# A change to a kernel

A Trainium2 kernel in raw Bass. Each change is traced through the code before it is run; then its result is given, and at the end why.

## The inputs

From the reference program:

~~~python
kernel_name = 'mk_perceiver_d1_seqx_r4_b5f116'
~~~

The reference program's inputs, by name, type and shape:

~~~text
x: float32 [2, 256, 256]
ctx_1024: float32 [2, 4096, 256]
mask_1x1xSxS2_bk0: bool [1, 1, 256, 4096]
L0_xattn_wq: float32 [256, 256]
L0_xattn_wk: float32 [256, 256]
L0_xattn_wv: float32 [256, 256]
L0_xattn_wo: float32 [256, 256]
L0_attn_Wq: float32 [256, 256]
L0_attn_bq: float32 [256]
L0_attn_Wk: float32 [256, 256]
L0_attn_bk: float32 [256]
L0_attn_Wv: float32 [256, 256]
L0_attn_bv: float32 [256]
L0_ffn_gate_w: float32 [256, 8]
L0_ffn_gate_up_w: float32 [8, 256, 1024]
L0_ffn_down_w: float32 [8, 512, 256]
~~~

## The kernel

This version passes the check below. Parts that the changes do not touch are left out, as marked.

~~~python
from contextlib import ExitStack
import concourse.bass as bass
from concourse import mybir
F32 = mybir.dt.float32
F32R = mybir.dt.float32r
BF16 = mybir.dt.bfloat16
I32 = mybir.dt.int32
U8 = mybir.dt.uint8
ALU = mybir.AluOpType
ACT = mybir.ActivationFunctionType
AX = mybir.AxisListType.X
P = 128
B, Q, E, S = 2, 256, 256, 4096
H, D = 16, 16
NH = B * H
T = B * Q // P
KIN = E // P
CK = 512
NC = S // CK
KT = S // P
UNITS = 8
UK = S // UNITS
UT = UK // P
PAIRS = NH // 2
PAIR_STEPS = 2 * UNITS
STEPS = PAIRS * PAIR_STEPS
GROUP = 16
NE, F = 8, 512
FT = F // P
PARTS = 2
MAX_ROW = 2 * D
ROWS = 3 * D + 2
GROUP_ROWS = 64
LEAD_B = 5
LEAD_A = LEAD_B + PAIR_STEPS + 7
PE_UNITS = (1, 3, 5, 7)
POOL_UNITS = (0, 2, 4, 6)
PE_SLICE, POOL_SLICE = (len(units) * UT * Q // NC for units in (PE_UNITS, POOL_UNITS))
HALVES = 5
HALF_STEPS = PAIR_STEPS // 2
HALF_KEYS = S // 2
QSLOTS = 4
PROBS = 6
RING = 3
BIG = 3.0e38
EPS = 1e-5
def unit_of(step):
    return step % PAIR_STEPS // 2
def head_of(step):
    return 2 * (step // PAIR_STEPS) + step % 2
def pool_units(step):
    return sum(unit_of(g) in POOL_UNITS for g in range(step + 1))
def rows_due(step):
    pair, last = divmod(step + LEAD_B + 1, PAIR_STEPS)
    return pair if last == 0 and 0 <= pair < PAIRS else None
def fold_due(step):
    pair = step // PAIR_STEPS - 1
    return pair if step % PAIR_STEPS == 1 and pair >= 0 else None
def ring_order():
    order = []
    for s in range(-LEAD_A, STEPS):
        if rows_due(s) is not None:
            order.append(("rows", rows_due(s), 0))
        if fold_due(s) is not None:
            order.append(("fold", fold_due(s), 0))
        if 0 <= s + LEAD_B < STEPS:
            order += [("scores", s + LEAD_B, 0), ("scores", s + LEAD_B, 1)]
    return order + [("fold", PAIRS - 1, 0)]
JOBS = ring_order()
TURN = {job: r for r, job in enumerate(JOBS)}
def perceiver_block(nc, x, ctx_in, mask_q, mask_k, wq, wk, wv, wo, sq, bq, sk, bk, sv, bv, gate_w, up_w, down_w, out):
    k_parts = nc.dram_tensor("k_parts", (PARTS, NH, D, S), F32, kind="Internal").ap()
    q_parts = nc.dram_tensor("q_parts", (PARTS, NH, D, Q), F32, kind="Internal").ap()
    with ExitStack() as ctx:
        def sb(name, shape, dt=F32):
            return ctx.enter_context(nc.sbuf_tensor(name, shape, dt))
        def sem(name):
            return ctx.enter_context(nc.semaphore(name))
        V = sb("V", [P, NH, KT, D + 1])
        qst = sb("qst", [P, QSLOTS, Q], F32R)
# ... lines 81 to 85 left out
        O = sb("O", [P, NH, Q // P, D + 1])
# ... lines 87 to 108 left out
        with ExitStack() as phase:
            def of_phase(name, shape, dt=F32):
                return phase.enter_context(nc.sbuf_tensor(name, shape, dt))
# ... lines 112 to 116 left out
            kp = of_phase("kp", [P, 2, 2, PARTS, CK], F32R)
            qp = of_phase("qp", [P, PARTS, KIN, B * Q], F32R)
        with ExitStack() as phase:
            def of_phase(name, shape, dt=F32):
                return phase.enter_context(nc.sbuf_tensor(name, shape, dt))
            kst_late = of_phase("kst_late", [P, HALVES - 1, HALF_KEYS], F32R)
            probs = of_phase("probs", [P, PROBS, UT * Q])
            kst_first = of_phase("kst_first", [P, HALF_KEYS], F32R)
            mask_bias = of_phase("mask_bias", [P, Q // P, S], BF16)
            mask_turned = of_phase("mask_turned", [P, len(PE_UNITS), UT, Q], BF16)
            mask_int = of_phase("mask_int", [P, len(POOL_UNITS), UT, Q], I32)
        def kst(half):
            slot = half % HALVES
            return kst_first[:, :] if slot == 0 else kst_late[:, slot - 1, :]
        with ExitStack() as phase:
            def of_phase(name, shape, dt=F32):
                return phase.enter_context(nc.sbuf_tensor(name, shape, dt))
# ... lines 134 to 141 left out
        V_flat = V[:].rearrange("p h k d -> p (h k d)")
        half = H * KT * (D + 1)
        w_raw = V_flat[:, half:half + 2 * KIN * E].rearrange("p (w a n) -> p w a n", w=2, a=KIN)
        raw_q = V_flat[:, half + 2560:half + 4608].bitcast(U8).rearrange("p (t k) -> p t k", t=Q // P)
        raw_k = V_flat[:, half + 4608:half + 6656].bitcast(U8).rearrange("p (k q) -> p k q", k=KT)
        raw_k_flat = V_flat[:, half + 4608:half + 6656].bitcast(U8)
        mask_turned_flat, mask_int_flat = (m[:].rearrange("p u k q -> p (u k q)") for m in (mask_turned, mask_int))
        oT = w_q[:].rearrange("p a n -> p (a n)")
        unused = xn[:].bitcast(BF16).rearrange("p t e -> p (t e)")
        up_sb = V_flat[:, 0:2 * KIN * 2 * F].rearrange("p (s a n) -> p s a n", s=2, a=KIN)
        down_sb = V_flat[:, 4096:4096 + 2 * FT * E].rearrange("p (s a n) -> p s a n", s=2, a=FT)
        self_w = V_flat[:, 6144:6144 + 3 * KIN * E].rearrange("p (w a n) -> p w a n", w=3, a=KIN)
        at = half
# ... lines 155 to 164 left out
        ps_a = ctx.enter_context(nc.psum_tensor("ps_a", [P, 2, 1024], F32))
        ring = ctx.enter_context(nc.psum_tensor("ring", [P, RING, 512], F32))
        ps_v = ctx.enter_context(nc.psum_tensor("ps_v", [P, 512], F32))
        BANK = [ps_a[:, 0, 0:512], ps_a[:, 0, 512:1024], ps_a[:, 1, 0:512], ps_a[:, 1, 512:1024],
# ... lines 169 to 171 left out
        mask_q_in, mask_k_in, self_in, out_done = (sem(n) for n in ("mask_q_in", "mask_k_in", "self_in", "out_done"))
# ... lines 173 to 184 left out
        masks_ready = sem("masks_ready")
        k_ps, kh_ready, v_ps = (sem(n) for n in ("k_ps", "kh_ready", "v_ps"))
        w_high_ready, w_split = (sem(n) for n in ("w_high_ready", "w_split"))
        ctx_high_ready, ctx_split = (sem(n) for n in ("ctx_high_ready", "ctx_split"))
        kl_ready = [sem(f"kl_ready{e}") for e in range(2)]
        v_stored = [sem(f"v_stored{j}") for j in range(2)]
        q_ps, q_high, q_split = sem("q_ps"), sem("q_high"), sem("q_split")
        a_ps, a_max, max_ready, neg_high, neg_ready = (sem(n) for n in (
            "a_ps", "a_max", "max_ready", "neg_high", "neg_ready"))
        ring_full, ring_done, pool_masked, pv_done, oT_ready = (sem(n) for n in (
            "ring_full", "ring_done", "pool_masked", "pv_done", "oT_ready"))
        attn_ready, aT_ps, aT_ready, wo_ps = (sem(n) for n in ("attn_ready", "aT_ps", "aT_ready", "wo_ps"))
        qk2_ps, qk2_ready, v2_ps, v2_ready = (sem(n) for n in ("qk2_ps", "qk2_ready", "v2_ps", "v2_ready"))
        s2_ps, s2_ready, p2_ready = (sem(n) for n in ("s2_ps", "s2_ready", "p2_ready"))
        p2T_ps, p2T_ready, o2_ps = (sem(n) for n in ("p2T_ps", "p2T_ready", "o2_ps"))
        gate_ps, gate_sub, gate_exp = sem("gate_ps"), sem("gate_sub"), sem("gate_exp")
        xnT_high_ready, xnT_split = sem("xnT_high_ready"), sem("xnT_split")
# ... lines 202 to 205 left out
        block = ctx.enter_context(nc.Block())
        def all_chunks(eng, chunk, after_first, after_q, before_last=lambda: None):
            with eng.Fori(0, NC // 2) as i:
                for c in range(2):
                    chunk(c, i)
            after_first()
            for c in range(NC, NC + 2):
                chunk(c, 0)
            after_q()
            with eng.Fori(0, NC // 2 - 2) as i:
                for c in range(NC + 2, NC + 4):
                    chunk(c, i)
            before_last()
            for c in range(2 * NC - 2, 2 * NC):
                chunk(c, 0)
        def projected(t):
            return BANK[t][:, E:2 * E] if t < T // 2 else BANK[4 + t][:, 0:E]
        @block.sync
        def _(sp):
# ... lines 225 to 231 left out
            sp.dma_start(xs[:], x.rearrange("(t p) e -> p t e", p=P)).then_inc(x_in, 16)
            sp.dma_start(raw_k, mask_k).then_inc(mask_k_in, 16)
            sp.dma_start(raw_q, mask_q.rearrange("(t p) k -> p t k", p=P)).then_inc(mask_q_in, 16)
            sp.dma_start(w_q[:], wq).then_inc(wq_in, 16)
# ... lines 236 to 240 left out
            def serve_chunk(c, i):
                b, j = c // NC, c % 2
                if c < 2 * NC - 2:
                    sp.wait_ge(ctx_split, i * 2 + (c + 1))
                    sp.dma_start(ctx_raw[:, j], ctx_in[i * 2 + (c + 2)]).then_inc(ctx_in_s[j], 16)
                for e in range(2):
                    sp.wait_ge(kl_ready[e], i * 2 + (c + 2))
                    rows = k_parts[:, b * H + e * 8:b * H + e * 8 + 8].rearrange("a h d k -> (h d) a k")
                    keys = bass.ds(i * (2 * CK) + (c % NC) * CK, CK)
                    sp.dma_start(rows[:, :, keys], kp[:, j, e].bitcast(F32)).then_inc(k_out[b][j], 16)
            def load_keys(half):
                pair, at = half // 2, half % 2 * HALF_KEYS
                for side in range(2):
                    n, base = 2 * pair + side, GROUP_ROWS * side
                    keys = slice(at, at + HALF_KEYS)
                    sp.dma_start(kst(half)[base:base + 2 * D, :].bitcast(F32),
                                 k_parts[0:2, n, :, keys]).then_inc(stack_in[half % HALVES], 16)
                    sp.dma_start(kst(half)[base + MAX_ROW + 2:base + ROWS, :].bitcast(F32),
                                 k_parts[0, n, :, keys]).then_inc(stack_in[half % HALVES], 16)
            def load_queries(pair):
                slot = pair % QSLOTS
                for side in range(2):
                    n, base = 2 * pair + side, GROUP_ROWS * side
                    sp.dma_start(qst[base:base + 2 * D, slot, :].bitcast(F32),
                                 q_parts[0:1, n].broadcast_to([2, D, Q])).then_inc(q_in[slot], 16)
                    sp.dma_start(qst[base + MAX_ROW + 2:base + ROWS, slot, :].bitcast(F32),
                                 q_parts[1, n]).then_inc(q_in[slot], 16)
            def serve_q():
                for e in range(KIN):
                    sp.wait_ge(q_split, e + 1)
                    for a in range(PARTS):
                        to = q_parts[a].rearrange("(b h) d q -> (h d) b q", b=B)[e * P:(e + 1) * P]
                        sp.dma_start(to, qp[:, a, e, :].bitcast(F32).rearrange("p (b q) -> p b q", b=B)).then_inc(q_out, 16)
            def load_first():
                sp.wait_ge(q_out, 16 * PARTS * KIN)
                for j in range(2):
                    sp.wait_ge(k_out[0][j], 16 * NC + 1)
                sp.wait_ge(max_rows_clear, 1)
                for pair in range(QSLOTS):
                    load_queries(pair)
                load_keys(0)
# ... lines 282 to 287 left out
            def load_up(e, s):
                sp.dma_start(up_sb[:, s], up_w[e]).then_inc(up_in[s], 16)
            def load_down(e, s):
                sp.dma_start(down_sb[:, s], down_w[e].rearrange("(a p) n -> p a n", p=P)).then_inc(down_in[s], 16)
# ... lines 292 to 315 left out
        def _(pool):
# ... lines 317 to 323 left out
            def rstds(n):
                pool.wait_ge(var_ready, n + 1)
                pool.tensor_tensor(rstd[:], var_eps[:], neg_half[:], ALU.pow).then_inc(rstd_ready, 1)
            pool.wait_ge(consts, 1)
            for side in range(2):
                rows = slice(GROUP_ROWS * side + MAX_ROW, GROUP_ROWS * side + MAX_ROW + 2)
                pool.memset(kst_first[rows, :].bitcast(F32), 1.0).then_inc(ones_set, 1)
                pool.memset(qst[rows, :, :].bitcast(F32), 0.0).then_inc(pool_consts, 1)
            pool.wait_ge(pool_consts, 6)
            pool.sem_inc(max_rows_clear, 1)
# ... lines 334 to 339 left out
            pool.affine_select(out=group_bias[:], in_=group_bias[:], compare_op=ALU.is_ge, fill=-BIG, base=0,
                               pattern=[[-GROUP, P // GROUP], [0, GROUP]], channel_multiplier=1).then_inc(pool_consts, 1)
            pool.wait_ge(pool_consts, 11)
            pool.affine_select(out=group_bias[:], in_=group_bias[:], compare_op=ALU.is_ge, fill=-BIG, base=GROUP - 1,
                               pattern=[[GROUP, P // GROUP], [0, GROUP]], channel_multiplier=-1).then_inc(consts, 1)
            pool.wait_ge(consts, 3)
            pool.wait_ge(masks_ready, 3 * NC)
            pool.wait_ge(w_split, 2)
            pool.memset(V[:, H:NH, :, D:D + 1], 1.0).then_inc(v_ones, 1)
            pool.wait_ge(v_ones, 2)
            pool.wait_ge(v_ps, 2 * B * NC)
            for j in range(2):
                pool.wait_ge(k_out[1][j], 16 * NC + 1)
            for slot in range(1, HALVES):
                for side in range(2):
                    rows = slice(GROUP_ROWS * side + MAX_ROW, GROUP_ROWS * side + MAX_ROW + 2)
                    pool.memset(kst(slot)[rows, :].bitcast(F32), 1.0).then_inc(ones_set, 1)
            pool.wait_ge(ones_set, 2 * HALVES)
            def mask_unit(g):
                pool.wait_ge(ring_done, TURN["scores", g, 1] + 1)
                tile = probs[:, g % PROBS, :]
                keep = mask_int[:, POOL_UNITS.index(unit_of(g))].rearrange("p k q -> p (k q)")
                pool.tensor_tensor(tile.bitcast(I32), tile.bitcast(I32), keep, ALU.mult).then_inc(pool_masked, 1)
            def split_max(pair):
                pool.wait_ge(max_ready, pair + 1)
                heads = neg_max[:, 2 * pair:2 * pair + 2, :].rearrange("p n t -> p (n t)")
                high, low = neg_parts[:, pair % 2, :, 0], neg_parts[:, pair % 2, :, 1]
                pool.tensor_copy(high.bitcast(F32R), heads).then_inc(neg_high, 1)
                pool.wait_ge(neg_high, pair + 1)
                pool.tensor_tensor(low.bitcast(F32R), heads, high, ALU.subtract).then_inc(neg_ready, 1)
            def clear_max_rows(pair):
                pool.wait_ge(ring_full, TURN["scores", PAIR_STEPS * (pair + 1) - 1, 1] + 1)
                pool.wait_ge(pool_masked, pool_units(PAIR_STEPS * (pair + 1) + 1))
                for side in range(2):
                    rows = slice(GROUP_ROWS * side + MAX_ROW, GROUP_ROWS * side + MAX_ROW + 2)
                    pool.memset(qst[rows, pair % QSLOTS, :].bitcast(F32), 0.0).then_inc(max_rows_clear, 1)
                pool.wait_ge(max_rows_clear, 2 * pair + 3)
            split_max(0)
            for g in range(STEPS):
                pair, i = divmod(g, PAIR_STEPS)
                if unit_of(g) in POOL_UNITS:
                    mask_unit(g)
                if i == 1 and 1 <= pair <= PAIRS - QSLOTS:
                    clear_max_rows(pair - 1)
                if i == 9 and pair + 1 < PAIRS:
                    split_max(pair + 1)
            rstds(1)
            def low_weights(base, e):
                s = e % 2
                pool.wait_ge(up_high_ready, base + (e + 1))
                pool.tensor_tensor(up_low[:, s], up_sb[:, s], up_high[:, s].bitcast(F32),
                                   ALU.subtract).then_inc(up_split, 1)
                pool.wait_ge(down_high_ready, base + (e + 1))
                pool.tensor_tensor(down_low[:, s], down_sb[:, s], down_high[:, s].bitcast(F32),
                                   ALU.subtract).then_inc(down_split, 1)
# ... lines 395 to 401 left out
        def _(act):
            act.wait_ge(consts, 1)
            act.activation(ident_bf[:], ident[:], ACT.Copy).then_inc(consts, 1)
            def high_chunk(c, i):
                j = c % 2
                act.wait_ge(ctx_in_s[j], i * 16 + 16 * (c // 2 + 1))
                act.activation(ctx_high[:, j], ctx_raw[:, j], ACT.Copy).then_inc(ctx_high_ready, 1)
            def split_k(c, i):
                b, j = c // NC, c % 2
                if c in (NC, NC + 1):
                    act.wait_ge(k_out[0][j], 16 * NC + 1)
                else:
                    act.wait_ge(k_out[b][j], i * 32 + (32 * (c % NC // 2) + 1))
                for e in range(2):
                    act.wait_ge(k_ps, i * 4 + (2 * c + e + 1))
                    act.activation(kp[:, j, e, 0, :], BANK[e], ACT.Copy).then_inc(kh_ready, 1)
                if b == 0:
                    act.wait_ge(mask_k_in, 16)
                    at = i * (2 * POOL_SLICE) + c * POOL_SLICE
                    part = bass.ds(at, POOL_SLICE)
                    raw = bass.ds(at + len(PE_UNITS) * UT * Q, POOL_SLICE)
                    act.activation(mask_int_flat[:, part], raw_k_flat[:, raw], ACT.Copy).then_inc(masks_ready, 1)
                if c < 2 * NC - 2:
                    act.wait_ge(v_ps, i * 4 + 2 * (c + 1))
                    high_chunk(c + 2, i)
            for w, arrived in enumerate((wk_in, wv_in)):
                act.wait_ge(arrived, 16)
                act.activation(w_high[:, w], w_raw[:, w], ACT.Copy).then_inc(w_high_ready, 1)
                high_chunk(w, 0)
            def turn_x():
                for k in range(T // 2):
                    act.wait_ge(xnT_ps, 2 * (k + 1))
                    act.activation(xnT[:, :, k * 2 * P:(k + 1) * 2 * P].rearrange("p a (t q) -> p t a q", t=2),
                                   BANK[6 + k].rearrange("p (t a q) -> p t a q", t=2, a=KIN), ACT.Copy).then_inc(xnT_ready, 2)
            def high_q():
                for e in range(KIN):
                    act.wait_ge(q_ps, e + 1)
                    act.activation(qp[:, 0, e, :], BANK[6 + e], ACT.Copy, scale=float(D) ** -0.5).then_inc(q_high, 1)
            all_chunks(act, split_k, turn_x, high_q)
            def copy_xnT(n):
                for t in range(T):
                    act.wait_ge(xnT_ps, T * n + t + 1)
                    act.activation(xnT[:, :, t * P:(t + 1) * P],
                                   BANK[t][:, 0:E].rearrange("p (a q) -> p a q", a=KIN), ACT.Copy).then_inc(xnT_ready, 1)
            def copy_aT(first, last):
                for t in range(first, last):
                    act.wait_ge(aT_ps, t + 1)
                    act.activation(aT[:, t, :], BANK[t][:, 0:E], ACT.Copy).then_inc(aT_ready, 1)
            def exp_half(g, c):
                act.wait_ge(ring_full, TURN["scores", g, c] + 1)
                if c == 0 and g >= PROBS:
                    act.wait_ge(pv_done, g - PROBS + 1)
                act.activation(probs[:, g % PROBS, c * 512:(c + 1) * 512], ring[:, TURN["scores", g, c] % RING, :],
                               ACT.Exp).then_inc(ring_done, 1)
            def copy_rows(pair):
                turn = TURN["rows", pair, 0]
                act.wait_ge(ring_full, turn + 1)
                for side in range(2):
                    rows = slice(GROUP_ROWS * side + MAX_ROW, GROUP_ROWS * side + MAX_ROW + 2)
                    ins = act.activation(qst[rows, pair % QSLOTS, :], ring[rows, turn % RING, 0:Q], ACT.Copy)
                ins.then_inc(ring_done, 1)
            def copy_oT(pair):
                act.wait_ge(pv_done, PAIR_STEPS * (pair + 1))
                act.activation(oT[:], ps_v[:, :], ACT.Copy).then_inc(oT_ready, 1)
            def store_o(pair):
                turn = TURN["fold", pair, 0]
                act.wait_ge(ring_full, turn + 1)
                act.activation(O[:, 2 * pair:2 * pair + 2, :, :].rearrange("p n t d -> p (n t d)"),
                               ring[:, turn % RING, 0:4 * (D + 1)], ACT.Copy).then_inc(ring_done, 1)
# ... lines 471 to 486 left out
            def high_up(base, e):
                s = e % 2
                act.wait_ge(up_in[s], base * 8 + 16 * (e // 2 + 1))
                if e >= 2:
                    act.wait_ge(up_ps, base * FT + FT * (e - 1))
                act.activation(up_high[:, s], up_sb[:, s], ACT.Copy).then_inc(up_high_ready, 1)
            def high_down(base, e):
                s = e % 2
                act.wait_ge(down_in[s], base * 8 + 16 * (e // 2 + 1))
                if e >= 2:
                    act.wait_ge(down_ps, base * T + T * (e - 1))
                act.activation(down_high[:, s], down_sb[:, s], ACT.Copy).then_inc(down_high_ready, 1)
# ... lines 499 to 527 left out
            def gates(base, e):
                for f in range(FT):
                    act.wait_ge(up_ps, base * FT + (FT * e + f + 1))
                    act.activation(silu[:, f % 2, :], BANK[2 * (f % 2)], ACT.Silu).then_inc(silu_ready, 1)
                    act.wait_ge(hid_ready, base * FT + (FT * e + f + 1))
                    act.activation(hid_high[:, e % 2, f, :], hid[:, f % 2, :], ACT.Copy).then_inc(hid_high_ready, 1)
# ... lines 534 to 541 left out
        def _(dve):
            count = [0]
            def link(ins):
                count[0] += 1
                ins.then_inc(dve_own, 1)
                dve.wait_ge(dve_own, count[0])
            def mark(ins):
                count[0] += 1
                ins.then_inc(dve_own, 1)
# ... lines 551 to 564 left out
            def layer_norm(n):
                dve.wait_ge(dve_own, count[0])
                dve.tensor_scalar(var_eps[:], mean_var[:, :, 1], EPS, None, ALU.add).then_inc(var_ready, 1)
                dve.wait_ge(rstd_ready, n + 1)
                for t in range(T):
                    dve.tensor_scalar(xn[:, t, :], xs[:, t, :], mean_var[:, t, 0:1], rstd[:, t:t + 1],
                                      ALU.subtract, ALU.mult).then_inc(xn_ready, 1)
            for j in range(2):
                dve.sem_inc(v_stored[j], 1)
# ... lines 574 to 576 left out
            def low_chunk(c, i):
                dve.wait_ge(ctx_high_ready, i * 2 + (c + 1))
                dve.tensor_tensor(ctx_low[:, c % 2], ctx_raw[:, c % 2], ctx_high[:, c % 2].bitcast(F32),
                                  ALU.subtract).then_inc(ctx_split, 1)
            def store_kv(c, i):
# ... lines 582 to 589 left out
                    dve.tensor_copy(to, BANK[2 + 2 * j + v].rearrange("p (k h d) -> p h k d", k=2, h=H)
                                    ).then_inc(v_stored[j], 1)
                if c < 2 * NC - 2:
                    low_chunk(c + 2, i)
                if b == 0:
                    dve.wait_ge(mask_k_in, 16)
                    part = bass.ds(i * (2 * PE_SLICE) + c * PE_SLICE, PE_SLICE)
                    dve.tensor_scalar(mask_turned_flat[:, part], raw_k_flat[:, part], BIG, -BIG, ALU.mult,
                                      ALU.add).then_inc(masks_ready, 1)
                    dve.wait_ge(mask_q_in, 16)
                    keys = bass.ds(i * (2 * CK) + c * CK, CK)
                    dve.tensor_scalar(mask_bias[:, :, keys], raw_q[:, :, keys], BIG, -BIG, ALU.mult,
                                      ALU.add).then_inc(masks_ready, 1)
            for w in range(2):
                dve.wait_ge(w_high_ready, w + 1)
# ... lines 605 to 609 left out
            layer_norm(0)
            def split_q():
                for e in range(KIN):
                    dve.wait_ge(q_high, e + 1)
                    dve.scalar_tensor_tensor(qp[:, 1, e, :], BANK[6 + e], float(D) ** -0.5,
                                             qp[:, 0, e, :].bitcast(F32), ALU.mult, ALU.subtract).then_inc(q_split, 1)
            all_chunks(dve, store_kv, lambda: dve.wait_ge(masks_ready, 3 * NC), split_q)
            for n in range(NE):
                ins = dve.memset(rank[:, n:n + 1], float(NE - n))
            mark(ins)
            mark(dve.memset(ones_row[:], 1.0))
            dve.wait_ge(v_stored[1], B * NC + 1)
            dve.memset(ps_v[:, :], 0.0).then_inc(pv_clear, 1)
            def maxima(a):
                t, keys = a % PAIR_STEPS // 2 % 2, a % PAIR_STEPS // 4
                pair, side = a // PAIR_STEPS, a % 2
                dve.wait_ge(a_ps, a + 1)
                dve.tensor_tensor_reduce(unused[:, a % 2 * 1024:(a % 2 + 1) * 1024], ps_a[:, a % 2, :],
                                         mask_bias[:, t, keys * 1024:(keys + 1) * 1024],
                                         1.0, -BIG, ALU.add, ALU.max,
                                         unit_max[:, pair % 2, 2 * side + t, keys:keys + 1]).then_inc(a_max, 1)
            def negate_max(pair):
                dve.wait_ge(a_max, PAIR_STEPS * (pair + 1))
                dve.tensor_reduce(neg_max[:, 2 * pair:2 * pair + 2, :].rearrange("p n t -> p (n t)"),
                                  unit_max[:, pair % 2], AX, ALU.max, negate=True).then_inc(max_ready, 1)
            def normalise(b):
                heads = slice(b * H, (b + 1) * H)
                kept = any_kept[:, heads, :]
                link(dve.tensor_scalar(kept, neg_max[:, heads, :], 1e38, None, ALU.is_lt))
                dve.wait_ge(ring_done, TURN["fold", (b + 1) * H // 2 - 1, 0] + 1)
                link(dve.tensor_tensor(norm[:, heads, :], O[:, heads, :, D], kept, ALU.mult))
                link(dve.reciprocal(norm[:, heads, :], norm[:, heads, :]))
                link(dve.tensor_tensor(norm[:, heads, :], norm[:, heads, :], kept, ALU.mult))
                for t in range(2):
                    dve.tensor_tensor(attn[:, 2 * b + t, :].rearrange("p (h d) -> p h d", h=H),
                                      O[:, heads, t, 0:D], norm[:, heads, t:t + 1].broadcast_to([P, H, D]),
                                      ALU.mult).then_inc(attn_ready, 1)
            def add_attention(t):
                dve.wait_ge(wo_ps, t + 1)
                return dve.tensor_tensor(xs[:, t, :], xs[:, t, :], projected(t), ALU.add)
            for a in range(STEPS):
                maxima(a)
                if a % PAIR_STEPS == PAIR_STEPS - 1:
                    negate_max(a // PAIR_STEPS)
            dve.wait_ge(max_ready, PAIRS)
            normalise(0)
            normalise(1)
            tile_stats(0, T, add_attention)
            layer_norm(1)
            def copy_values(tiles):
                for t in tiles:
                    dve.wait_ge(v2_ps, t + 1)
                    dve.tensor_copy(v2[:, t, :], BANK[t][:, 0:E]).then_inc(v2_ready, 1)
# ... lines 663 to 673 left out
            def add_self_attention(t):
                dve.wait_ge(o2_ps, t + 1)
                return dve.scalar_tensor_tensor(xs[:, t, :], BANK[4 + t][:, 256:512], tk[:, 3, t:t + 1], xs[:, t, :],
                                                ALU.mult, ALU.add)
# ... lines 678 to 684 left out
            def wide(col):
                return col.rearrange("p (t o) -> p t o", o=1).broadcast_to([P, T, NE])
# ... lines 687 to 691 left out
            def softmax():
                dve.wait_ge(gate_exp, 1)
                link(dve.tensor_reduce(tk[:, 5, :], lg[:, 1], AX, ALU.add))
                link(dve.reciprocal(tk[:, 5, :], tk[:, 5, :]))
                link(dve.tensor_tensor(lg[:, 2], lg[:, 1], wide(tk[:, 5, :]), ALU.mult))
            def pick(values, best, chosen):
                link(dve.tensor_reduce(tk[:, best, :], values, AX, ALU.max))
                link(dve.tensor_tensor(lg[:, 3], values, wide(tk[:, best, :]), ALU.is_equal))
                link(dve.tensor_tensor(lg[:, 3], lg[:, 3], ranks, ALU.mult))
                link(dve.tensor_reduce(tk[:, 4, :], lg[:, 3], AX, ALU.max))
                link(dve.tensor_tensor(chosen, lg[:, 3], wide(tk[:, 4, :]), ALU.is_equal))
            def pick_first():
                pick(lg[:, 2], 6, lg[:, 4])
                link(dve.scalar_tensor_tensor(lg[:, 5], lg[:, 4], -2.0, lg[:, 2], ALU.mult, ALU.add))
            def expert_weights():
                link(dve.tensor_tensor(tk[:, 5, :], tk[:, 6, :], tk[:, 7, :], ALU.add))
                link(dve.reciprocal(tk[:, 5, :], tk[:, 5, :]))
                link(dve.tensor_tensor(lg[:, 4], lg[:, 4], lg[:, 6], ALU.add))
                link(dve.tensor_tensor(lg[:, 4], lg[:, 4], lg[:, 2], ALU.mult))
                link(dve.tensor_tensor(wgt[:].rearrange("p n t -> p t n"), lg[:, 4], wide(tk[:, 5, :]), ALU.mult))
            def hidden(base, e, beside=()):
                for f in range(FT):
                    dve.wait_ge(silu_ready, base * FT + (FT * e + f + 1))
                    dve.tensor_tensor(hid[:, f % 2, :], silu[:, f % 2, :], BANK[2 * (f % 2) + 1],
                                      ALU.mult).then_inc(hid_ready, 1)
                    dve.wait_ge(hid_high_ready, base * FT + (FT * e + f + 1))
                    dve.tensor_tensor(hid_low[:, e % 2, f, :], hid[:, f % 2, :], hid_high[:, e % 2, f, :].bitcast(F32),
                                      ALU.subtract).then_inc(hid_split, 1)
                    if beside:
                        beside[f]()
            def add_expert(base, e):
                for t in range(T):
                    dve.wait_ge(down_ps, base * T + (T * e + t + 1))
                    dve.scalar_tensor_tensor(xs[:, t, :], BANK[4 + t][:, 0:E], wgt[:, base + e, t:t + 1],
                                             xs[:, t, :], ALU.mult, ALU.add).then_inc(summed, 1)
# ... lines 727 to 735 left out
        def _(pe):
            def transpose_xn(n, first_bank):
                for t in range(T):
                    pe.wait_ge(xn_ready, T * n + t + 1)
                    for a in range(KIN):
                        ins = pe.transpose(BANK[first_bank + t][:, a * P:(a + 1) * P], xn[:, t, a * P:(a + 1) * P],
                                           ident[:])
                    ins.then_inc(xnT_ps, 1)
            def product(out, high, low, to_high, to_low, start, stop):
                pe.matmul(out, high, to_high, start=start, stop=False)
                pe.matmul(out, high, to_low, start=False, stop=False)
                return pe.matmul(out, low, to_high, start=False, stop=stop)
# ... lines 748 to 767 left out
            def turn_x():
                for t in range(T):
                    pe.wait_ge(xn_ready, t + 1)
                    for a in range(KIN):
                        at = ((t % 2) * KIN + a) * P
                        ins = pe.transpose(BANK[6 + t // 2][:, at:at + P], xn[:, t, a * P:(a + 1) * P], ident[:])
                    ins.then_inc(xnT_ps, 1)
            def project_q():
                pe.wait_ge(wq_in, 16)
                pe.wait_ge(xnT_ready, T)
                for e in range(KIN):
                    for a in range(KIN):
                        ins = pe.matmul(BANK[6 + e], w_q[:, a, e * P:(e + 1) * P], xnT[:, a, :],
                                        start=(a == 0), stop=(a == KIN - 1))
                    ins.then_inc(q_ps, 1)
# ... lines 783 to 785 left out
            def scores_for_max(a, c):
# ... lines 787 to 789 left out
                if c == 0:
# ... lines 791 to 793 left out
                    if a % PAIR_STEPS == 0:
                        pe.wait_ge(q_in[slot], 64 * (pair // QSLOTS + 1))
                        pe.wait_ge(max_rows_clear, 2 * max(pair - QSLOTS + 1, 0) + 1)
                    if a >= 2:
                        pe.wait_ge(a_max, a - 1)
# ... lines 799 to 803 left out
            def take_turn(job):
                if TURN[job] >= RING:
                    pe.wait_ge(ring_done, TURN[job] - RING + 1)
                return ring[:, TURN[job] % RING, :]
            def turn_max(pair):
                pe.wait_ge(neg_ready, pair + 1)
                bank = take_turn(("rows", pair, 0))
                for side in range(2):
                    for t in range(2):
                        at = GROUP_ROWS * side + MAX_ROW
                        ins = pe.matmul(bank[at:at + 2, t * P:(t + 1) * P], neg_parts[:, pair % 2, 2 * side + t, :],
                                        ident[:], start=True, stop=True)
                ins.then_inc(ring_full, 1)
            def add_mask(g, c):
                bias = mask_turned[:, PE_UNITS.index(unit_of(g))].rearrange("p k q -> p (k q)")
                pe.matmul(take_turn(("scores", g, c)), ident_bf[:], bias[:, c * 512:(c + 1) * 512],
                          start=True, stop=False, skip_group_check=True)
            def scores(g, c):
                masked = unit_of(g) in PE_UNITS
                half, base, slot = g // HALF_STEPS, GROUP_ROWS * (g % 2), g // PAIR_STEPS % QSLOTS
                if g % PAIR_STEPS == 0 and c == 0:
                    pe.wait_ge(ring_done, TURN["rows", g // PAIR_STEPS, 0] + 1)
                bank = take_turn(("scores", g, c))
                for k in range(2):
                    key = unit_of(g) % (UNITS // 2) * UK + (2 * c + k) * P
                    ins = pe.matmul(bank[:, k * Q:(k + 1) * Q], kst(half)[base:base + ROWS, key:key + P],
                                    qst[base:base + ROWS, slot, :], start=not masked, stop=True, skip_group_check=masked)
                ins.then_inc(ring_full, 1)
            def values(g):
                n, u, side = head_of(g), unit_of(g), g % 2
                if u in POOL_UNITS:
                    pe.wait_ge(pool_masked, pool_units(g))
                else:
                    pe.wait_ge(ring_done, TURN["scores", g, 1] + 1)
                if g % PAIR_STEPS == 0 and g > 0:
                    pe.wait_ge(oT_ready, g // PAIR_STEPS)
                for k in range(UT):
                    ins = pe.matmul(ps_v[32 * k:32 * k + D + 1, side * Q:(side + 1) * Q], V[:, n, u * UT + k, :],
                                    probs[:, g % PROBS, k * Q:(k + 1) * Q], start=(u == 0 and side == 0),
                                    stop=(u == UNITS - 1), skip_group_check=True)
                ins.then_inc(pv_done, 1)
            def fold_o(pair):
                pe.wait_ge(oT_ready, pair + 1)
                bank = take_turn(("fold", pair, 0))
                for k in range(4):
                    ins = pe.matmul(bank[:, k * (D + 1):(k + 1) * (D + 1)], oT[:, k * P:(k + 1) * P], fold[:, 0:D + 1],
                                    start=True, stop=True)
                ins.then_inc(ring_full, 1)
            for e in range(2):
                pe.wait_ge(kl_ready[e], B * NC + 1)
            for j in range(2):
                pe.wait_ge(v_stored[j], B * NC + 1)
            pe.wait_ge(masks_ready, 3 * NC)
            pe.wait_ge(consts, 3)
            pe.wait_ge(v_ones, 2)
            pe.wait_ge(pv_clear, 1)
            def turn_attn(first, last):
                for t in range(first, last):
                    pe.wait_ge(attn_ready, t + 1)
                    for a in range(KIN):
                        ins = pe.transpose(BANK[t][:, a * P:(a + 1) * P], attn[:, t, a * P:(a + 1) * P], ident[:])
                    ins.then_inc(aT_ps, 1)
            def project_attn(first, last):
                pe.wait_ge(wo_in, 16)
                for t in range(first, last):
                    pe.wait_ge(aT_ready, t + 1)
                    for a in range(KIN):
                        ins = pe.matmul(projected(t), aT[:, t, a * P:(a + 1) * P], w_o[:, a, :],
                                        start=(a == 0), stop=(a == KIN - 1))
                    ins.then_inc(wo_ps, 1)
            def step(s):
                a, g = s + LEAD_A, s + LEAD_B
                if rows_due(s) is not None:
                    turn_max(rows_due(s))
                if fold_due(s) is not None:
                    fold_o(fold_due(s))
                if 0 <= g < STEPS and unit_of(g) in PE_UNITS:
                    for c in range(2):
                        add_mask(g, c)
                for c in range(2):
                    if a < STEPS:
                        scores_for_max(a, c)
                    if 0 <= g < STEPS:
# ... lines 887 to 889 left out
            for s in range(-LEAD_A, STEPS):
                step(s)
            pe.wait_ge(a_max, STEPS)
            turn_attn(0, T // 2)
            fold_o(PAIRS - 1)
# ... lines 895 to 907 left out
            def self_values(tiles):
                for t in tiles:
                    for a in range(KIN):
                        pe.matmul(BANK[t][:, 0:E], xnT[:, a, t * P:(t + 1) * P], self_w[:, 2, a, :],
                                  start=(a == 0), stop=False)
                    pe.matmul(BANK[t][:, 0:E], ones_row[:], bias_v[:], start=False, stop=True).then_inc(v2_ps, 1)
            self_values(range(T // 2))
            pe.wait_ge(qk2_ready, 2 * KIN)
# ... lines 916 to 935 left out
            def up(base, e):
                pe.wait_ge(up_split, base + (e + 1))
                for f in range(FT):
                    if e or f >= 2:
                        pe.wait_ge(hid_ready, base * FT + (FT * e + f - 1))
                    for m in range(2):
                        for a in range(KIN):
                            col = m * F + f * P
                            ins = product(BANK[2 * (f % 2) + m], up_high[:, e % 2, a, col:col + P],
                                          up_low[:, e % 2, a, col:col + P], xnT_high[:, a, :], xnT_low[:, a, :],
                                          a == 0, a == KIN - 1)
                    ins.then_inc(up_ps, 1)
            def down(base, e):
                pe.wait_ge(hid_split, base * FT + FT * (e + 1))
                pe.wait_ge(down_split, base + (e + 1))
                pe.wait_ge(summed, base * T + (T * e + 1))
                for t in range(T):
                    for f in range(FT):
                        cols = slice(t * P, (t + 1) * P)
                        ins = product(BANK[4 + t][:, 0:E], hid_high[:, e % 2, f, cols], hid_low[:, e % 2, f, cols],
                                      down_high[:, e % 2, f, :], down_low[:, e % 2, f, :], f == 0, f == FT - 1)
                    ins.then_inc(down_ps, 1)
# ... lines 958 to 967 left out
def kernel(x, ctx_1024, mask_1x1xSxS2_bk0, L0_xattn_wq, L0_xattn_wk, L0_xattn_wv, L0_xattn_wo, L0_attn_Wq,
           L0_attn_bq, L0_attn_Wk, L0_attn_bk, L0_attn_Wv, L0_attn_bv, L0_ffn_gate_w, L0_ffn_gate_up_w,
           L0_ffn_down_w):
    import numpy as np
    import concourse.bacc as bacc
    from concourse.bass_utils import run_bass_kernel_spmd
    def turned(w):
        return np.asarray(w).T.reshape(KIN, P, E).transpose(1, 0, 2)
    mask = np.asarray(mask_1x1xSxS2_bk0).reshape(Q, S)
    units = mask.T.reshape(UNITS, UK, Q)
    turned_mask = np.concatenate([units[u] for u in PE_UNITS + POOL_UNITS])
    turned_mask = turned_mask.reshape(KT, P, Q).transpose(1, 0, 2)
    chunks = np.asarray(ctx_1024).reshape(B * NC, CK, KIN, P).transpose(0, 3, 2, 1)
    ups = np.asarray(L0_ffn_gate_up_w).reshape(NE, KIN, P, 2 * F).transpose(0, 2, 1, 3)
    arrays = {
        "x": np.asarray(x).reshape(B * Q, E), "ctx_in": chunks, "mask_q": mask, "mask_k": turned_mask,
        "wq": turned(L0_xattn_wq), "wk": turned(L0_xattn_wk), "wv": turned(L0_xattn_wv), "wo": turned(L0_xattn_wo),
        "sq": turned(L0_attn_Wq), "bq": np.asarray(L0_attn_bq).reshape(KIN, P).T,
# ... lines 986 to 991 left out
    args = {name: nc.dram_tensor(name, a.shape, mybir.dt.from_np(a.dtype), kind="ExternalInput").ap()
            for name, a in arrays.items()}
    out = nc.dram_tensor("out", (B * Q, E), F32, kind="ExternalOutput").ap()
# ... lines 995 to 998 left out
~~~

## The check

Each version is built for the chip and then run in the instruction-level simulator with its race detector on. The run must end, and the outputs must be finite and agree with the reference within bounds. A version can fail by a data race, a semaphore race, a deadlock, NaN or inf, wrong values, a read of memory that it has not written, or a refusal by the build. The simulator fills memory that was never written with NaN and refuses most reads of bytes that still belong to an earlier tile.

## Change 1, to the kernel above

~~~diff
--- before.py
+++ after.py
@@ -31,16 +31,14 @@
 MAX_ROW = 2 * D
 ROWS = 3 * D + 2
 GROUP_ROWS = 64
-LEAD_B = 5
+LEAD_B = 3
 LEAD_A = LEAD_B + PAIR_STEPS + 7
-PE_UNITS = (1, 3, 5, 7)
-POOL_UNITS = (0, 2, 4, 6)
-PE_SLICE, POOL_SLICE = (len(units) * UT * Q // NC for units in (PE_UNITS, POOL_UNITS))
+SLICE = KT * Q // NC
 HALVES = 5
 HALF_STEPS = PAIR_STEPS // 2
 HALF_KEYS = S // 2
 QSLOTS = 4
-PROBS = 6
+PROBS = 4
 RING = 3
 BIG = 3.0e38
 EPS = 1e-5
@@ -48,8 +46,6 @@
     return step % PAIR_STEPS // 2
 def head_of(step):
     return 2 * (step // PAIR_STEPS) + step % 2
-def pool_units(step):
-    return sum(unit_of(g) in POOL_UNITS for g in range(step + 1))
 def rows_due(step):
     pair, last = divmod(step + LEAD_B + 1, PAIR_STEPS)
     return pair if last == 0 and 0 <= pair < PAIRS else None
@@ -120,11 +116,11 @@
             def of_phase(name, shape, dt=F32):
                 return phase.enter_context(nc.sbuf_tensor(name, shape, dt))
             kst_late = of_phase("kst_late", [P, HALVES - 1, HALF_KEYS], F32R)
+            spare = of_phase("spare", [P, 2 * UT * Q])
             probs = of_phase("probs", [P, PROBS, UT * Q])
             kst_first = of_phase("kst_first", [P, HALF_KEYS], F32R)
             mask_bias = of_phase("mask_bias", [P, Q // P, S], BF16)
-            mask_turned = of_phase("mask_turned", [P, len(PE_UNITS), UT, Q], BF16)
-            mask_int = of_phase("mask_int", [P, len(POOL_UNITS), UT, Q], I32)
+            mask_turned = of_phase("mask_turned", [P, UNITS, UT, Q], BF16)
         def kst(half):
             slot = half % HALVES
             return kst_first[:, :] if slot == 0 else kst_late[:, slot - 1, :]
@@ -145,7 +141,7 @@
         raw_q = V_flat[:, half + 2560:half + 4608].bitcast(U8).rearrange("p (t k) -> p t k", t=Q // P)
         raw_k = V_flat[:, half + 4608:half + 6656].bitcast(U8).rearrange("p (k q) -> p k q", k=KT)
         raw_k_flat = V_flat[:, half + 4608:half + 6656].bitcast(U8)
-        mask_turned_flat, mask_int_flat = (m[:].rearrange("p u k q -> p (u k q)") for m in (mask_turned, mask_int))
+        mask_turned_flat = mask_turned[:].rearrange("p u k q -> p (u k q)")
         oT = w_q[:].rearrange("p a n -> p (a n)")
         unused = xn[:].bitcast(BF16).rearrange("p t e -> p (t e)")
         up_sb = V_flat[:, 0:2 * KIN * 2 * F].rearrange("p (s a n) -> p s a n", s=2, a=KIN)
@@ -191,8 +187,7 @@
         q_ps, q_high, q_split = sem("q_ps"), sem("q_high"), sem("q_split")
         a_ps, a_max, max_ready, neg_high, neg_ready = (sem(n) for n in (
             "a_ps", "a_max", "max_ready", "neg_high", "neg_ready"))
-        ring_full, ring_done, pool_masked, pv_done, oT_ready = (sem(n) for n in (
-            "ring_full", "ring_done", "pool_masked", "pv_done", "oT_ready"))
+        ring_full, ring_done, pv_done, oT_ready = (sem(n) for n in ("ring_full", "ring_done", "pv_done", "oT_ready"))
         attn_ready, aT_ps, aT_ready, wo_ps = (sem(n) for n in ("attn_ready", "aT_ps", "aT_ready", "wo_ps"))
         qk2_ps, qk2_ready, v2_ps, v2_ready = (sem(n) for n in ("qk2_ps", "qk2_ready", "v2_ps", "v2_ready"))
         s2_ps, s2_ready, p2_ready = (sem(n) for n in ("s2_ps", "s2_ready", "p2_ready"))
@@ -355,11 +350,6 @@
                     rows = slice(GROUP_ROWS * side + MAX_ROW, GROUP_ROWS * side + MAX_ROW + 2)
                     pool.memset(kst(slot)[rows, :].bitcast(F32), 1.0).then_inc(ones_set, 1)
             pool.wait_ge(ones_set, 2 * HALVES)
-            def mask_unit(g):
-                pool.wait_ge(ring_done, TURN["scores", g, 1] + 1)
-                tile = probs[:, g % PROBS, :]
-                keep = mask_int[:, POOL_UNITS.index(unit_of(g))].rearrange("p k q -> p (k q)")
-                pool.tensor_tensor(tile.bitcast(I32), tile.bitcast(I32), keep, ALU.mult).then_inc(pool_masked, 1)
             def split_max(pair):
                 pool.wait_ge(max_ready, pair + 1)
                 heads = neg_max[:, 2 * pair:2 * pair + 2, :].rearrange("p n t -> p (n t)")
@@ -369,20 +359,14 @@
                 pool.tensor_tensor(low.bitcast(F32R), heads, high, ALU.subtract).then_inc(neg_ready, 1)
             def clear_max_rows(pair):
                 pool.wait_ge(ring_full, TURN["scores", PAIR_STEPS * (pair + 1) - 1, 1] + 1)
-                pool.wait_ge(pool_masked, pool_units(PAIR_STEPS * (pair + 1) + 1))
                 for side in range(2):
                     rows = slice(GROUP_ROWS * side + MAX_ROW, GROUP_ROWS * side + MAX_ROW + 2)
                     pool.memset(qst[rows, pair % QSLOTS, :].bitcast(F32), 0.0).then_inc(max_rows_clear, 1)
                 pool.wait_ge(max_rows_clear, 2 * pair + 3)
-            split_max(0)
-            for g in range(STEPS):
-                pair, i = divmod(g, PAIR_STEPS)
-                if unit_of(g) in POOL_UNITS:
-                    mask_unit(g)
-                if i == 1 and 1 <= pair <= PAIRS - QSLOTS:
-                    clear_max_rows(pair - 1)
-                if i == 9 and pair + 1 < PAIRS:
-                    split_max(pair + 1)
+            for pair in range(PAIRS):
+                split_max(pair)
+                if pair >= QSLOTS - 1 and pair + 1 < PAIRS:
+                    clear_max_rows(pair + 1 - QSLOTS)
             rstds(1)
             def low_weights(base, e):
                 s = e % 2
@@ -415,12 +399,6 @@
                 for e in range(2):
                     act.wait_ge(k_ps, i * 4 + (2 * c + e + 1))
                     act.activation(kp[:, j, e, 0, :], BANK[e], ACT.Copy).then_inc(kh_ready, 1)
-                if b == 0:
-                    act.wait_ge(mask_k_in, 16)
-                    at = i * (2 * POOL_SLICE) + c * POOL_SLICE
-                    part = bass.ds(at, POOL_SLICE)
-                    raw = bass.ds(at + len(PE_UNITS) * UT * Q, POOL_SLICE)
-                    act.activation(mask_int_flat[:, part], raw_k_flat[:, raw], ACT.Copy).then_inc(masks_ready, 1)
                 if c < 2 * NC - 2:
                     act.wait_ge(v_ps, i * 4 + 2 * (c + 1))
                     high_chunk(c + 2, i)
@@ -593,7 +571,7 @@
                     low_chunk(c + 2, i)
                 if b == 0:
                     dve.wait_ge(mask_k_in, 16)
-                    part = bass.ds(i * (2 * PE_SLICE) + c * PE_SLICE, PE_SLICE)
+                    part = bass.ds(i * (2 * SLICE) + c * SLICE, SLICE)
                     dve.tensor_scalar(mask_turned_flat[:, part], raw_k_flat[:, part], BIG, -BIG, ALU.mult,
                                       ALU.add).then_inc(masks_ready, 1)
                     dve.wait_ge(mask_q_in, 16)
@@ -815,11 +793,10 @@
                                         ident[:], start=True, stop=True)
                 ins.then_inc(ring_full, 1)
             def add_mask(g, c):
-                bias = mask_turned[:, PE_UNITS.index(unit_of(g))].rearrange("p k q -> p (k q)")
+                bias = mask_turned[:, unit_of(g)].rearrange("p k q -> p (k q)")
                 pe.matmul(take_turn(("scores", g, c)), ident_bf[:], bias[:, c * 512:(c + 1) * 512],
                           start=True, stop=False, skip_group_check=True)
             def scores(g, c):
-                masked = unit_of(g) in PE_UNITS
                 half, base, slot = g // HALF_STEPS, GROUP_ROWS * (g % 2), g // PAIR_STEPS % QSLOTS
                 if g % PAIR_STEPS == 0 and c == 0:
                     pe.wait_ge(ring_done, TURN["rows", g // PAIR_STEPS, 0] + 1)
@@ -827,14 +804,11 @@
                 for k in range(2):
                     key = unit_of(g) % (UNITS // 2) * UK + (2 * c + k) * P
                     ins = pe.matmul(bank[:, k * Q:(k + 1) * Q], kst(half)[base:base + ROWS, key:key + P],
-                                    qst[base:base + ROWS, slot, :], start=not masked, stop=True, skip_group_check=masked)
+                                    qst[base:base + ROWS, slot, :], start=False, stop=True, skip_group_check=True)
                 ins.then_inc(ring_full, 1)
             def values(g):
                 n, u, side = head_of(g), unit_of(g), g % 2
-                if u in POOL_UNITS:
-                    pe.wait_ge(pool_masked, pool_units(g))
-                else:
-                    pe.wait_ge(ring_done, TURN["scores", g, 1] + 1)
+                pe.wait_ge(ring_done, TURN["scores", g, 1] + 1)
                 if g % PAIR_STEPS == 0 and g > 0:
                     pe.wait_ge(oT_ready, g // PAIR_STEPS)
                 for k in range(UT):
@@ -877,7 +851,7 @@
                     turn_max(rows_due(s))
                 if fold_due(s) is not None:
                     fold_o(fold_due(s))
-                if 0 <= g < STEPS and unit_of(g) in PE_UNITS:
+                if 0 <= g < STEPS:
                     for c in range(2):
                         add_mask(g, c)
                 for c in range(2):
@@ -974,9 +948,7 @@
     def turned(w):
         return np.asarray(w).T.reshape(KIN, P, E).transpose(1, 0, 2)
     mask = np.asarray(mask_1x1xSxS2_bk0).reshape(Q, S)
-    units = mask.T.reshape(UNITS, UK, Q)
-    turned_mask = np.concatenate([units[u] for u in PE_UNITS + POOL_UNITS])
-    turned_mask = turned_mask.reshape(KT, P, Q).transpose(1, 0, 2)
+    turned_mask = mask.T.reshape(KT, P, Q).transpose(1, 0, 2)
     chunks = np.asarray(ctx_1024).reshape(B * NC, CK, KIN, P).transpose(0, 3, 2, 1)
     ups = np.asarray(L0_ffn_gate_up_w).reshape(NE, KIN, P, 2 * F).transpose(0, 2, 1, 3)
     arrays = {
~~~

### Trace

1. The diff, hunk by hunk.
 - Constants: `LEAD_B` 5 to 3 (so `LEAD_A` 28 to 26), `PROBS` 6 to 4, the unit tuples removed, `SLICE` added.
 - `pool_units` is removed.
 - SBUF: `spare` is added before `probs`, `mask_turned` grows to all 8 units, and `mask_int` is gone.
 - The view `mask_int_flat` is gone.
 - The semaphore `pool_masked` is gone.
 - Pool: `mask_unit` is removed, `clear_max_rows` loses one wait, and its loop now runs by pair.
 - ScalarE `split_k`: the mask copy and its `.then_inc(masks_ready, 1)` are removed.
 - VectorE `store_kv`: the slice of `mask_turned_flat` is `SLICE` wide.
 - PE: `add_mask` runs for every unit, `scores` always has `start=False`, and `values` always waits on `ring_done`.
 - Host: the turned mask is in natural order.

2. Space. UT = 512/128 = 4. `probs` was 6 x 1024 x 4 = 24576 B. It is now 16384 B, with 8192 B of `spare` in front, so `kst_first` keeps its address. The masks were 4 x 1024 x 2 = 8192 B plus 4 x 1024 x 4 = 16384 B, and now take 16384 B in one buffer. The phase shrinks by 8192 B, and the new `mask_turned` lies inside the former span of the two mask buffers. `spare` has no reader in the printed lines. Space is no obstacle.

3. Mask slices. `SLICE` = 32 x 256 / 8 = 1024. Chunk c = 0 of trip i = 0 writes 0..1023 and c = 1 writes 1024..2047. Trip i = 2 starts at 4096. Trip i = 3 with c = 1 starts at 6144 + 1024 = 7168 and ends at 8191. `mask_turned_flat` has 8 x 4 x 256 = 8192 elements, and `raw_k_flat` is 2048 words, or 8192 bytes. Both are covered exactly. The host order is now key tile by key tile, so unit u is tiles 4u..4u+3, which is what `mask_turned[:, unit_of(g)]` expects. Indices and values agree.

4. Does each removed increment have a matching reduction in its waits? For `pool_masked`, the increment was in `mask_unit`. Its waits were in `clear_max_rows` and `values`, and both are removed. Nothing printed still names it, nor `pool_units`, `PE_UNITS` or `mask_int`.

5. The same question for `masks_ready`. Before the change each b == 0 chunk gave three increments: the ScalarE copy of `mask_int_flat`, the VectorE write of `mask_turned_flat`, and the VectorE write of `mask_bias`. `all_chunks` runs `eng.Fori(0, NC // 2)` with c = 0, 1. NC = 4096/512 = 8, so that is 4 trips of 2 chunks, all with `b, j = c // NC, c % 2` giving b = 0. The total was 8 x 3 = 24 = `3 * NC`.
 After the change only the two VectorE increments remain: 2 after chunk 0, 4 after trip 0, 12 after trip 2, 16 after trip 3. Later calls use c = 8..15, so b = 1 and the `if b == 0:` bodies are not emitted. The final count is 16.

6. Which waits remain? `all_chunks(dve, store_kv, lambda: dve.wait_ge(masks_ready, 3 * NC), split_q)` is in no hunk, and neither are `pool.wait_ge(masks_ready, 3 * NC)` and PE's `pe.wait_ge(masks_ready, 3 * NC)`. All three still ask for 24. `store_kv` is partly left out, but the printed increments already summed to exactly 24 beforehand, and the diff adds no increment anywhere. No printed line supplies the missing 8.

7. Where does this bite first? VectorE reaches `after_first()` straight after its fourth loop trip with `masks_ready` at 16 at most, so it stays at the wait for 24. It then never runs `store_kv` for c = 8 or 9, nor `split_q`. `q_split` stays at 0, so SP's `sp.wait_ge(q_split, e + 1)` cannot pass. For c = 8, `low_chunk(c + 2, i)` is never issued, so `ctx_split` stops and SP's chunk loads stop with it. PE and ScalarE stop soon after. Pool blocks on its own copy of the wait, or on an earlier one. No other engine holds an increment of `masks_ready`, so nothing can release VectorE.

8. Does anything unordered come before that point? The part ahead of the wait is changed only in the removed ScalarE copy and the wider VectorE slice. That slice is read after `dve.wait_ge(mask_k_in, 16)`, as the old one was. Its operands are a U8 SBUF input and a BF16 SBUF output, the same kinds as before. The ScalarE removal drops only a reader and a writer, and the `k_ps`, `kh_ready` and `v_ps` lines around it are intact. No earlier fault shows in the printed lines.

9. The rest, briefly. In the Pool loop, pair 3 does `split_max(3)`, then `clear_max_rows(0)`, which waits for the scores of step 15 and raises `max_rows_clear` to 3. PE needs 2 x 1 + 1 = 3 at a = 64, issued at s = 38, while step 15's scores were issued at s = 12. That order holds. The last clear is at pair 6, `clear_max_rows(3)`, reaching 1 + 2 x 4 = 9, which is what pair 7 asks for: 2 x 4 + 1.

10. Ring and `probs`. `add_mask(g, 1)` away from rows and fold turns needs the ring entry of `scores(g-1, 0)` drained. With g = s + 3, that exp needs `pv_done` of g - 1 - 4 + 1 = s - 1, and `values` through s - 1 gives s. At g = 4, s = 1, the need is `pv_done` >= 0, which is trivial. The smaller ring of probability tiles therefore makes no cycle. The mask product starts the whole 512-column bank with `start=True`, and both key products then add with `start=False`, which fits the accumulation rule on the Trainium skill's PSUM page: a matmul without the first flag adds where the bit is set.

11. Weighing. The later attention phase appears sound but is never reached. The decisive fact is 16 increments against three waits for 24, the first of them in VectorE's own stream between its b = 0 and b = 1 chunks. It is certain on every schedule and precedes any possible fault in the ring. The forecast is a hang during the key and value projection. The only reservation is the unprinted part of `store_kv`, which the diff does not touch.

Verdict before the run: it deadlocks (chance of passing: 3 in 100).

### Result

The version deadlocked.

~~~text
DeadlockException: Deadlock detected!
simulate(): machine quiescent with 31 timeline(s) still parked — deadlock:
  core 0 I-123: parked on SemWait { wait: SyncWait { sync_type: semaphore, id: 150, ant_name: Some("kl_ready0"), wait_mode: sem_ge_imm, wait_value: Some(10), wait_reg: None }, receive_overhead_ns: 0 }
  core 0 I-2527: parked on SemWait { wait: SyncWait { sync_type: semaphore, id: 142, ant_name: Some("masks_ready"), wait_mode: sem_ge_imm, wait_value: Some(24), wait_reg: None }, receive_overhead_ns: 11 }
  core 0 I-3698: parked on SemWait { wait: SyncWait { sync_type: semaphore, id: 150, ant_name: Some("kl_ready0"), wait_mode: sem_ge_imm, wait_value: Some(10), wait_reg: None }, receive_overhead_ns: 29 }
  core 0 I-520: parked on SemWait { wait: SyncWait { sync_type: semaphore, id: 142, ant_name: Some("masks_ready"), wait_mode: sem_ge_imm, wait_value: Some(24), wait_reg: None }, receive_overhead_ns: 8 }
  core 0 I-747: parked on SemWait { wait: SyncW
~~~

## Trying a fix

Steps 5 to 7 found it: the two timelines parked on `masks_ready` for 24 are waits for `3 * NC`, while the total stops at 16. The two on `kl_ready0` for 10 follow downstream; the fifth entry is cut. All three waits must ask for `2 * NC`.

~~~diff
--- before.py
+++ after.py
@@ -339,5 +339,5 @@
                                pattern=[[GROUP, P // GROUP], [0, GROUP]], channel_multiplier=-1).then_inc(consts, 1)
             pool.wait_ge(consts, 3)
-            pool.wait_ge(masks_ready, 3 * NC)
+            pool.wait_ge(masks_ready, 2 * NC)
             pool.wait_ge(w_split, 2)
             pool.memset(V[:, H:NH, :, D:D + 1], 1.0).then_inc(v_ones, 1)
@@ -592,5 +592,5 @@
                     dve.scalar_tensor_tensor(qp[:, 1, e, :], BANK[6 + e], float(D) ** -0.5,
                                              qp[:, 0, e, :].bitcast(F32), ALU.mult, ALU.subtract).then_inc(q_split, 1)
-            all_chunks(dve, store_kv, lambda: dve.wait_ge(masks_ready, 3 * NC), split_q)
+            all_chunks(dve, store_kv, lambda: dve.wait_ge(masks_ready, 2 * NC), split_q)
             for n in range(NE):
                 ins = dve.memset(rank[:, n:n + 1], float(NE - n))
@@ -828,5 +828,5 @@
             for j in range(2):
                 pe.wait_ge(v_stored[j], B * NC + 1)
-            pe.wait_ge(masks_ready, 3 * NC)
+            pe.wait_ge(masks_ready, 2 * NC)
             pe.wait_ge(consts, 3)
             pe.wait_ge(v_ones, 2)
~~~

Sixteen is exactly the full count of the two VectorE writes over eight chunks, so each wait passes only when both masks are complete and the raw bytes in `V` are free. Reuse of `neg_parts` is still ordered through `max_ready`, and the ring with `PROBS` at 4 makes no cycle in the printed lines. The remaining risk is the left-out ScalarE order around `copy_oT`, which may assume the old lead. Chance of passing: 88 in 100.

The patched version failed with a data race.

~~~text
RaceCondition: Serialization hazard (Pool instruction with Q7 core 2 writing SBUF partitions 32-47 then Pool instruction with Q7 core 0 writing SBUF partitions 32-47): the earlier instruction is Pool instruction #39 and engine Pool is only synchronized with Pool instructions through #38 when the current instruction issues; two Q7 cores both reading, or both writing, the same 16 SBUF partitions at the same time can corrupt data and hang the Pool engine (seen on trn2 hardware). Make the Pool engine wait for the earlier instruction's completion before it issues the current one.
Earlier instruction:
I-550 :  PL TensorTensor wait:S[neg_high]>=4 out=[dt.float32r@neg_parts_set+9:[[16, 128], [2, 4]]] in=[dt.float32@neg_max_set+12:[[64, 128], [1, 4]], dt.float32@neg_parts_set+8:[[16, 128], [2, 4]]] op=AluOpType.subtract  update:S[neg_ready]++1
Current instruction:
[cut]
~~~

### A second try, on top of the first

The first fault is gone: the run now gets past `masks_ready`, and a second one that it hid shows. The earlier instruction waits for `neg_high` at 4, so it is the `low` subtraction of `split_max(3)`, on 128 partitions, where core 2 writes 32-47. The current instruction is cut. In the Pool loop `clear_max_rows(0)` follows, and its first `memset` starts at partition `MAX_ROW` = 32, where core 0 counts from the operand's start. Its only wait left is on `ring_full`, which does not cover that subtraction. The change removed the `pool_masked` wait, which covered later `mask_unit` work and so the subtraction too. A repair has to wait for `neg_ready`. At the end of `split_max` it covers every clear; the clears already end with their own wait.

~~~diff
--- before.py
+++ after.py
@@ -358,4 +358,5 @@
                 pool.wait_ge(neg_high, pair + 1)
                 pool.tensor_tensor(low.bitcast(F32R), heads, high, ALU.subtract).then_inc(neg_ready, 1)
+                pool.wait_ge(neg_ready, pair + 1)
             def clear_max_rows(pair):
                 pool.wait_ge(ring_full, TURN["scores", PAIR_STEPS * (pair + 1) - 1, 1] + 1)
~~~

Each `split_max(pair)` raises `neg_ready` once, so `pair + 1` is reached by Pool's own completed subtraction and the wait cannot deadlock. It comes before the first `memset` of `clear_max_rows`. The two memsets of one clear lie on partitions 32-33 and 96-97, so they share no group, and the wait on `max_rows_clear` guards the next `split_max`. What remains is the unprinted ScalarE order and a later fault not reached so far. Chance of passing: 88 in 100.

The patched version passed the check.

The run confirms both repairs together: three waits for 16, and Pool waiting for its own subtraction. The patch cures both faults in the simulator, though the patched version was not run on a chip. It gives up any overlap of that subtraction with the next Pool instruction, also after `split_max` of pairs 0, 1, 2 and 15, where no clear follows. The doubt of both tries about the left-out ScalarE order was a guess at lines that are not printed. The second try says that a repair has to wait for `neg_ready`. That is too strict: any wait before the `memset` that is ordered behind the completion of the subtraction would do.

## Why change 1 failed

The rule comes from the code: a `wait_ge` passes only if the increments already made, with those that can still arrive, reach its value. Before the change, the ScalarE copy into `mask_int_flat` supplied the third increment of each `b == 0` chunk, and so made `3 * NC` right. A chip would hang too, since by the code no increment can arrive there either.

The second fault has another rule. The Trainium skill's GPSIMD page states that consecutive Pool instructions are no barrier between the Q7 cores. Two cores may then meet on the same 16 partitions when operands start at different partitions, as `low` and `rows` do. Before the change, `clear_max_rows` waited ahead of its memsets for `pool_masked` to count all the `mask_unit` calls up to the current step, and the last four of those calls came after the latest `split_max` in Pool's stream. That wait looked like bookkeeping for the masks, but it also kept the clear behind the subtraction.

The trace in hindsight. Steps 5 and 6 decided the first run: 16 increments against three unchanged waits for 24.

Step 4 paired the increments and waits of `pool_masked`, but did not ask what else the removed wait ordered. Step 9 moved `clear_max_rows` directly behind `split_max` and checked only the counts between Pool and PE. Step 11 is therefore false in "The later attention phase appears sound": the second run found a race there.

Step 9 is also false in "The last clear is at pair 6, `clear_max_rows(3)`, reaching 1 + 2 x 4 = 9, which is what pair 7 asks for". `NH` is 32, so `PAIRS` is 16. The last clear is at pair 14, `clear_max_rows(11)`, reaching 1 + 2 x 12 = 25, which pair 15 asks for.

Step 7 follows `q_split`, but SP likely meets the `kl_ready` wait for 10 earlier. The unseen part of `store_kv`, the reservation in step 11, did not fill the missing count: the run parked at the wait for 24. The patched version passed with `PROBS` at 4, which bears out the outcome of step 10.

To carry over. When a change removes an instruction that carries a `then_inc` on a shared semaphore, recount the increments over all loop trips and compare the total with every wait on that semaphore on every engine, especially waits written as a multiple of the chunk count. When it removes a wait, ask also which earlier instructions of the same engine that wait covered, above all on Pool, where program order does not hold the Q7 cores apart.
